# A change to a kernel

A Trainium2 kernel in raw Bass. Each change is traced through the code before it is run; then its result is given, and at the end why.

## The inputs

The reference program's inputs, by name, type and shape:

~~~text
x: float32 [1, 1024, 128]
ctx_1024: float32 [1, 6404, 128]
L0_attn_qkv_w: float32 [128, 384]
L0_attn_qkv_b: float32 [384]
L0_attn_proj_w: float32 [128, 128]
L0_attn_proj_b: float32 [128]
L0_ffn_gate_w: float32 [8, 128]
L0_ffn_w13_weight: float32 [8, 512, 128]
L0_ffn_w2_weight: float32 [8, 128, 256]
~~~

## The kernel

This version passes the check below. Parts that the changes do not touch are left out, as marked.

~~~python
import concourse.bass as bass
from concourse import mybir
from contextlib import ExitStack
P = 128
N = 1024
C = 128
H = 16
D = C // H
F = 6404
NE = 8
INTER = 256
TB = N // P
HALF = N // 2
HB = TB // 2
EPS = 1e-5
SCALE = float(D) ** -0.5
PARTS = 3
PAIRS = PARTS * D
MROW = PARTS * PAIRS
ONES = 0x3F803F80
GH = 4
NG = H // GH
VW = 32
KB = N // P
UNITS = 2 * NG
STEPS = UNITS * KB
UT = GH * HB
LEAD = 4
MAX_TILES = UNITS * UT
FB = F // P
FR = F - FB * P
CTX_CHUNKS = -(-(FB + 1) // 4)
CTX_EARLY = 5
CTX_LOADS = 5
XJ = FB + 1
XA = 2 * XJ
LAG = 3
WT_CHUNKS = NE + NE // 2
PROJ = (54, 3)
ACC = XJ + LAG
WT_FIRST, WT_EVERY = 10, 6
def max_tiles_at(n):
    first = UT + LEAD + 2 * n
    return range(min(first, MAX_TILES), min(first + 2, MAX_TILES))
def max_tile_of(t):
    u, i = divmod(t, UT)
    half, g = divmod(u, NG)
    return u, GH * g + i // HB, HB * half + i % HB
def context_chunk(c):
    blocks = range(4 * c, min(4 * c + 4, FB + 1))
    return blocks, 4 * c * P, min(4 * P, F - 4 * c * P)
def last_of_chunk(k):
    j = k % XJ
    return j % 4 == 3 or j == FB
def chunk_of(k):
    th, j = divmod(k, XJ)
    return CTX_CHUNKS * th + j // 4
def first_tile_of(c):
    return XJ * (c // CTX_CHUNKS) + 4 * (c % CTX_CHUNKS)
def weight_chunk_at(k):
    w = (k - WT_FIRST) // WT_EVERY
    return w if k >= WT_FIRST and (k - WT_FIRST) % WT_EVERY == 0 and w < WT_CHUNKS else None
def build(nc, x, ctx, qkv_w, qkv_b, proj_w, proj_b, gate_w, w13, w2, out, kept_k, kept_q):
# ... lines 64 to 68 left out
    ALU = mybir.AluOpType
    ACT = mybir.ActivationFunctionType
    AX = mybir.AxisListType
    stack = ExitStack()
    with stack:
        def sb(name, shape, dt, scope=stack):
            return scope.enter_context(nc.sbuf_tensor(name, shape, dt))
        def sem(name):
            return stack.enter_context(nc.semaphore(name))
# ... lines 78 to 90 left out
        stage = sb("stage", [P, 2, 512], f32)
# ... lines 92 to 99 left out
        att_T = sb("att_T", [P, HALF], f32, att)
# ... lines 101 to 112 left out
        k_rest = sb("k_rest", [P, N], f32, pre)
        q_rest = att_rows[:, :, :].rearrange("p t c -> p (t c)")
        pre.close()
        probs = sb("probs", [P, 2, GH, HALF], f32, att)
        o_T = sb("o_T", [P, 2, HALF], f32, att)
        att.close()
        cross_only = ExitStack()
        gelu = sb("gelu", [P, 2, HALF], f32, cross_only)
        hid = sb("hid", [P, 3, HALF], f32, cross_only)
        hid_hi = sb("hid_hi", [P, 3, HALF], f32r, cross_only)
        hid_lo = sb("hid_lo", [P, 3, HALF], f32r, cross_only)
        ctx_hi = sb("ctx_hi", [P, 2, 4 * C], f32r, cross_only)
        ctx_lo = sb("ctx_lo", [P, 2, 4 * C], f32r, cross_only)
        cross_only.close()
        experts_only = ExitStack()
        silu = sb("silu", [P, 2, HALF], f32, experts_only)
        act = sb("act", [P, 3, HALF], f32, experts_only)
        act_hi = sb("act_hi", [P, 4, HALF], f32r, experts_only)
        act_lo = sb("act_lo", [P, 4, HALF], f32r, experts_only)
        room = sb("room", [P, 1024], f32, experts_only)
        w13_T_hi = sb("w13_T_hi", [P, NE * 2 * INTER], f32r, experts_only)
        w13_T_lo = sb("w13_T_lo", [P, NE * 2 * INTER], f32r, experts_only)
        w2_T_hi = sb("w2_T_hi", [P, NE * 2 * C], f32r, experts_only)
        w2_T_lo = sb("w2_T_lo", [P, NE * 2 * C], f32r, experts_only)
        x1b_T_hi = sb("x1b_T_hi", [P, HALF], f32r, experts_only)
        x1b_T_lo = sb("x1b_T_lo", [P, HALF], f32r, experts_only)
        acc_T = sb("acc_T", [P, 2, HALF], f32, experts_only)
        router = sb("router", [P, 8, HB, NE], f32, experts_only)
        pair = sb("pair", [P, 2, HB * NE * NE], f32, experts_only)
        small = sb("small", [P, 4, HB], f32, experts_only)
        logits = sb("logits", [P, HB, NE], f32, experts_only)
        combine = sb("combine", [P, TB, NE], f32, experts_only)
        rows_only = ExitStack()
        w13_rows = sb("w13_rows", [P, 4 * NE, C], f32, rows_only)
        w2_rows = sb("w2_rows", [P, NE, INTER], f32, rows_only)
        rows_only.close()
        x2_T = sb("x2_T", [P, 2, HALF], f32, experts_only)
        x2_T_hi = sb("x2_T_hi", [P, 2, HALF], f32r, experts_only)
        x2_T_lo = sb("x2_T_lo", [P, 2, HALF], f32r, experts_only)
        experts_only.close()
        x1_T_hi = (x1a_T_hi, x1b_T_hi)
        x1_T_lo = (x1a_T_lo, x1b_T_lo)
        psum = stack.enter_context(nc.psum_tensor("psum", [P, 8, 512], f32))
        def pair_of_banks(n):
            b = 2 * (n % 2)
            return psum[:, b:b + 2, :].rearrange("p b c -> p (b c)")
        def score_bank(n):
            return psum[:, 4 + n % 3, :]
        pv_bank = psum[:, 7, :]
        acc_banks = (psum[:, 7, :], psum[:, 3, :])
        weight_bank = psum[:, 1, :]
        gate_up_banks = (psum[:, 4:6, :], psum[:, 6:8, :])
        down_banks = (psum[:, 1, :], psum[:, 3, :])
# ... lines 166 to 170 left out
        experts_here = sem("experts_here")
# ... lines 172 to 182 left out
        vec_ready = sem("vec_ready")
        vec_free = sem("vec_free")
# ... lines 185 to 191 left out
        pv_done = sem("pv_done")
# ... lines 193 to 197 left out
        xa_high = sem("xa_high")
        xa_low = (sem("xa_low_even"), sem("xa_low_odd"))
        xa_summed = sem("xa_summed")
        ctx_high = sem("ctx_high")
        ctx_low = sem("ctx_low")
        wt_ready = sem("wt_ready")
        wt_taken = sem("wt_taken")
        wt_split = sem("wt_split")
        acc_taken = sem("acc_taken")
        x2_split = sem("x2_split")
        shifted = sem("shifted")
        exp_ready = sem("exp_ready")
        gate_ready = sem("gate_ready")
        up_ready = sem("up_ready")
        moe_silu = sem("moe_silu")
        moe_act = sem("moe_act")
        act_high = sem("act_high")
        act_low = (sem("act_low_even"), sem("act_low_odd"))
        down_ready = sem("down_ready")
        down_taken = sem("down_taken")
        normed = sem("normed")
        stored = sem("stored")
        block = stack.enter_context(nc.Block())
        @block.sync
        def _(sp):
            def stack_k(heads, n):
                sp.wait_ge(stack_set, 2 * n + 1)
                sp.wait_ge(k_kept, 16 * PARTS)
                src = kept_k.rearrange("j d h t -> (j d) h t")[:, heads, :].rearrange("r h t -> r (h t)")
                src = src.unsqueeze(0).broadcast_to([PARTS] + list(src.shape))
                sp.dma_start(k_stack[0:MROW, heads, :].rearrange("r h t -> r (h t)"), src).then_inc(stacked[n], 16)
            def stack_q(half, heads, n):
                sp.wait_ge(stack_set, 2 * n + 2 if n < 2 else 5)
                sp.wait_ge(q_kept[half], 16 * PARTS)
                for a in range(PARTS):
                    src = kept_q[half, a][:, heads, :].rearrange("d h t -> d (h t)")
                    src = src.unsqueeze(0).broadcast_to([PARTS] + list(src.shape))
                    sp.dma_start(q_stack[PAIRS * a:PAIRS * (a + 1), half, heads, :].rearrange("r h t -> r (h t)"),
                                 src).then_inc(stacked[n], 16)
# ... lines 237 to 262 left out
            stack_q(1, slice(0, H), 2)
            sp.dma_start(ctx_rest[:, :], ctx[0, FB * P:F, :]).then_inc(ctx_rest_here, 16)
            sp.dma_start(wproj[:, :], proj_w).then_inc(proj_here, 16)
            sp.dma_start(bias_p[:, :], proj_b.partition_broadcast(P)).then_inc(proj_here, 16)
            sp.dma_start(gate_T[:, :], gate_w.rearrange("e c -> c e"), allow_slow_non_contiguous=True).then_inc(proj_here, 16)
            for u in range(UNITS):
                half, g = divmod(u, NG)
                sp.wait_ge(m_made, u + 1)
                for a in range(PARTS):
                    dst = q_stack[MROW + a:MROW + a + 1, half, GH * g:GH * (g + 1), :]
                    sp.dma_start(dst.rearrange("o h (b q) -> o (h b) q", q=P), m_parts[:, u % 2, a, :]).then_inc(m_rows, 16)
            sp.wait_ge(pv_done, STEPS)
            sp.dma_start(w13_rows[:, :, :], w13.rearrange("e (b p) c -> p (e b) c", p=P)).then_inc(experts_here, 16)
# ... lines 276 to 283 left out
        def _(pool):
            links = [0]
            def link(ins):
                links[0] += 1
                ins.then_inc(pool_chain, 1)
                pool.wait_ge(pool_chain, links[0])
            link(nc.gpsimd.memset(ident[:, :], 0.0))
            nc.gpsimd.affine_select(out=ident[:, :], in_=ident[:, :], compare_op=ALU.not_equal, fill=1.0, base=0,
                                    pattern=[[-1, P]], channel_multiplier=1).then_inc(ident_made, 1)
            pool.wait_ge(ident_made, 1)
            first, later = slice(0, GH), slice(GH, H)
            nc.gpsimd.memset(k_stack[64:P, first, :].bitcast(u32), ONES).then_inc(stack_set, 1)
            nc.gpsimd.memset(q_stack[64:P, 0, first, :].bitcast(u32), 0).then_inc(stack_set, 1)
            nc.gpsimd.memset(k_stack[64:P, later, :].bitcast(u32), ONES).then_inc(stack_set, 1)
            nc.gpsimd.memset(q_stack[64:P, 0, later, :].bitcast(u32), 0).then_inc(stack_set, 1)
            nc.gpsimd.memset(q_stack[64:P, 1, :, :].bitcast(u32), 0).then_inc(stack_set, 1)
            pool.wait_ge(stack_set, 5)
            for c in range(CTX_CHUNKS):
                _, col, width = context_chunk(c)
                pool.wait_ge(score_done, c + 1)
                nc.gpsimd.tensor_tensor(ctx_T_lo[:, col:col + width], stage[:, c % 2, 0:width],
                                        ctx_T_hi[:, col:col + width].bitcast(f32), ALU.subtract).then_inc(ctx_split, 1)
            pool.wait_ge(x_here, 16)
            pool.wait_ge(proj_here, 48)
            nc.gpsimd.tensor_tensor(pre_norm[:, :, :], x_rows[:, :, :],
                                    bias_p[:, :].unsqueeze(1).broadcast_to([P, TB, C]), ALU.add).then_inc(pre_bias, 1)
# ... lines 310 to 313 left out
            def low_rows(c):
                blocks, _, _ = context_chunk(c % CTX_CHUNKS)
                whole = [b for b in blocks if b < FB]
                cols = slice(0, C * len(whole))
                rows = ctx_rows[:, whole[0]:whole[-1] + 1, :].rearrange("p j c -> p (j c)")
                pool.wait_ge(ctx_high, c + 1)
                low = nc.gpsimd.tensor_tensor(ctx_lo[:, c % 2, cols], rows, ctx_hi[:, c % 2, cols].bitcast(f32), ALU.subtract)
                if blocks[-1] == FB:
                    link(low)
                    at = slice(C * len(whole), C * len(whole) + C)
                    low = nc.gpsimd.tensor_tensor(ctx_lo[0:FR, c % 2, at], ctx_rest[:, :],
                                                  ctx_hi[0:FR, c % 2, at].bitcast(f32), ALU.subtract)
                low.then_inc(ctx_low, 1)
                pool.wait_ge(ctx_low, c + 1)
            def low_weights(w):
                dst_hi, dst_lo, at = (w13_T_hi, w13_T_lo, w) if w < NE else (w2_T_hi, w2_T_lo, w - NE)
                cols = slice(512 * at, 512 * (at + 1))
                pool.wait_ge(wt_taken, w + 1)
                nc.gpsimd.tensor_tensor(dst_lo[:, cols], stage[:, w % 2, :], dst_hi[:, cols].bitcast(f32),
                                        ALU.subtract).then_inc(wt_split, 1)
                pool.wait_ge(wt_split, w + 1)
            pool.wait_ge(pv_done, STEPS)
            low_rows(0)
            for k in range(XA):
                if last_of_chunk(k) and k + 1 < XA:
                    low_rows(chunk_of(k) + 1)
                if k % 2 == 1:
                    rows = FR if k % XJ == FB else P
                    pool.wait_ge(xa_high, k + 1)
                    nc.gpsimd.tensor_tensor(hid_lo[0:rows, k % 3, :], hid[0:rows, k % 3, :],
                                            hid_hi[0:rows, k % 3, :].bitcast(f32), ALU.subtract).then_inc(xa_low[1], 1)
                    pool.wait_ge(xa_low[1], k // 2 + 1)
                w = weight_chunk_at(k)
                if w is not None:
                    low_weights(w)
            for u in range(0, 4 * NE, 2):
                pool.wait_ge(act_high, u + 1)
                if u >= 4:
                    pool.wait_ge(down_ready, u // 2 - 1)
                nc.gpsimd.tensor_tensor(act_lo[:, u % 4, :], act[:, u % 3, :], act_hi[:, u % 4, :].bitcast(f32),
                                        ALU.subtract).then_inc(act_low[0], 1)
        @block.scalar
        def _(sc):
            sc.wait_ge(vec_ready, 1)
            nc.scalar.copy(x_T[:, HALF:N], pair_of_banks(0)[:, HALF:N]).then_inc(x_T_half, 1)
            sc.wait_ge(wqkv_here, 48)
            for n, (parts, made, w) in enumerate(((k_parts, k_made, 1), (q_parts, q_made, 0))):
                sc.wait_ge(vec_ready, n + 2)
                nc.scalar.activation(parts[:, 0, :], pair_of_banks(n + 1), ACT.Identity,
                                     bias=bias_col[:, w:w + 1]).then_inc(made, 1)
            for n, (parts, made, left) in enumerate(((k_parts, k_made, k_rest[:, :]), (q_parts, q_made, q_rest))):
                sc.wait_ge(vec_free, n + 2)
                nc.scalar.copy(parts[:, 1, :], left).then_inc(made, 1)
            def take_context(c):
                _, col, width = context_chunk(c)
                sc.wait_ge(score_ready, c + 1)
                nc.scalar.copy(ctx_T_hi[:, col:col + width], score_bank(c)[:, 0:width])
                if c >= 2:
                    sc.wait_ge(ctx_split, c - 1)
                nc.scalar.copy(stage[:, c % 2, 0:width], score_bank(c)[:, 0:width]).then_inc(score_done, 1)
            for c in range(CTX_CHUNKS):
                take_context(c)
            def take_pv(u):
                sc.wait_ge(pv_done, KB * (u + 1))
                if u >= 2:
                    sc.wait_ge(o_read, u - 1)
                nc.scalar.copy(o_T[:, u % 2, :], pv_bank).then_inc(pv_taken, 1)
            for n in range(STEPS):
                for hh in range(GH):
                    i = CTX_CHUNKS + GH * n + hh
                    sc.wait_ge(score_ready, i + 1)
                    if n >= 2 and hh == 0:
                        sc.wait_ge(pv_done, n - 1)
                    nc.scalar.activation(probs[:, n % 2, hh, :], score_bank(i), ACT.Exp, scale=SCALE).then_inc(score_done, 1)
                if n and n % KB == 0:
                    take_pv(n // KB - 1)
            take_pv(UNITS - 1)
            def high(k):
                rows = FR if k % XJ == FB else P
                sc.wait_ge(xa_hid, k + 1)
                if k >= 3:
                    sc.wait_ge(xa_summed, k - 2)
                nc.scalar.copy(hid_hi[0:rows, k % 3, :], hid[0:rows, k % 3, :]).then_inc(xa_high, 1)
            def take_acc(th):
                sc.wait_ge(xa_summed, XJ * (th + 1))
                nc.scalar.copy(acc_T[:, th, :], acc_banks[th]).then_inc(acc_taken, 1)
            def router_exp(th):
                sc.wait_ge(shifted, th + 1)
                nc.scalar.activation(router[:, 1, :, :], router[:, 0, :, :], ACT.Exp).then_inc(exp_ready, 1)
            for k in range(XA):
                rows = FR if k % XJ == FB else P
                sc.wait_ge(xa_ready, k + 1)
                if k >= 2:
                    sc.wait_ge(xa_hid, k - 1)
                nc.scalar.activation(gelu[0:rows, k % 2, :], score_bank(k)[0:rows, :], ACT.Gelu_apprx_tanh).then_inc(xa_gelu, 1)
                if k:
                    high(k - 1)
                w = weight_chunk_at(k)
                if w is not None:
                    dst, at = (w13_T_hi, w) if w < NE else (w2_T_hi, w - NE)
                    sc.wait_ge(wt_ready, w + 1)
                    nc.scalar.copy(dst[:, 512 * at:512 * (at + 1)], weight_bank)
                    if w >= 2:
                        sc.wait_ge(wt_split, w - 1)
                    nc.scalar.copy(stage[:, w % 2, :], weight_bank).then_inc(wt_taken, 1)
                if k == ACC:
                    take_acc(0)
                if k == ACC + 14:
                    router_exp(0)
            high(XA - 1)
            take_acc(1)
            def high_act(u):
                sc.wait_ge(moe_act, u + 1)
                if u >= 4:
                    sc.wait_ge(down_ready, u // 2 - 1)
                nc.scalar.copy(act_hi[:, u % 4, :], act[:, u % 3, :]).then_inc(act_high, 1)
            for u in range(4 * NE):
                sc.wait_ge(gate_ready, u + 1)
                if u >= 2:
                    sc.wait_ge(moe_act, u - 1)
                nc.scalar.activation(silu[:, u % 2, :], gate_up_banks[u % 2][:, 0, :], ACT.Silu).then_inc(moe_silu, 1)
                if u:
                    high_act(u - 1)
                if u == 11:
                    router_exp(1)
            high_act(4 * NE - 1)
        @block.tensor
        def _(pe):
            mm = nc.tensor.matmul
            jobs = [0]
            def vec_slot():
                n = jobs[0]
                jobs[0] += 1
                if n >= 2:
                    pe.wait_ge(vec_free, n - 1)
                return pair_of_banks(n)
            def half_transposes(slot, src, th):
                for b in range(HB):
                    last = nc.tensor.transpose(slot[:, P * b:P * (b + 1)], src[:, HB * th + b, :], ident[:, :])
                last.then_inc(vec_ready, 1)
# ... lines 454 to 488 left out
            def max_tile(t):
                _, h, tb = max_tile_of(t)
                half, b = divmod(tb, HB)
                slot = vec_slot()
                for n in range(2):
                    last = mm(slot[:, HALF * n:HALF * (n + 1)], q_stack[:, half, h, P * b:P * (b + 1)],
                              k_stack[:, h, HALF * n:HALF * (n + 1)], start=True, stop=True)
                last.then_inc(vec_ready, 1)
            def max_rows(u, behind=0):
                slot = vec_slot()
                pe.wait_ge(vec_free, jobs[0] - 1 - behind)
                nc.tensor.transpose(slot[0:UT, 0:P], neg_max[:, u, :], ident[:, :]).then_inc(vec_ready, 1)
            def attend_rows(u):
                slot = vec_slot()
                pe.wait_ge(pv_taken, u + 1)
                for b in range(HB):
                    last = nc.tensor.transpose(slot[:, P * b:P * (b + 1)], o_T[:, u % 2, P * b:P * (b + 1)], ident[:, :])
                last.then_inc(vec_ready, 1)
            def scores(n, hh):
                u, kb = divmod(n, KB)
                half, g = divmod(u, NG)
                i = CTX_CHUNKS + GH * n + hh
                h = GH * g + hh
                pe.wait_ge(score_done, i - 2)
                mm(score_bank(i), k_stack[:, h, P * kb:P * (kb + 1)], q_stack[:, half, h, :],
                   start=True, stop=True).then_inc(score_ready, 1)
            def weighted_sums(n):
                u, kb = divmod(n, KB)
                g = u % NG
                if kb == 0 and n:
                    pe.wait_ge(pv_taken, u)
                pe.wait_ge(score_done, CTX_CHUNKS + GH * (n + 1))
                for hh in range(GH):
                    last = mm(pv_bank[VW * hh:VW * (hh + 1), :], v_strip[:, kb, GH * g + hh, :], probs[:, n % 2, hh, :],
                              start=(kb == 0), stop=(kb == KB - 1))
                last.then_inc(pv_done, 1)
            def attended_T(th):
                slot = vec_slot()
                pe.wait_ge(vec_free, jobs[0] - 1)
                half_transposes(slot, att_rows, th)
            def project(th):
                slot = vec_slot()
                pe.wait_ge(vec_free, jobs[0] - 1)
                pe.wait_ge(proj_here, 48)
                for b in range(HB):
                    last = mm(slot[:, C * b:C * (b + 1)], att_T[:, P * b:P * (b + 1)], wproj[:, :], start=True, stop=True)
                last.then_inc(vec_ready, 1)
            def rows_to_T(th, norms):
                slot = vec_slot()
                pe.wait_ge(normed, norms)
                half_transposes(slot, x_rows, th)
# ... lines 540 to 577 left out
            def cross(k):
                th, j = divmod(k, XJ)
                rows = FR if j == FB else P
                if j == 0:
                    pe.wait_ge(vec_free, x1_jobs[th])
                if k >= 3:
                    pe.wait_ge(xa_hid, k - 2)
                bank = score_bank(k)[0:rows, :]
                cs = slice(P * j, P * j + rows)
                mm(bank, ctx_T_hi[:, cs], x1_T_hi[th][:, :], start=True, stop=False)
                mm(bank, ctx_T_hi[:, cs], x1_T_lo[th][:, :], start=False, stop=False)
                mm(bank, ctx_T_lo[:, cs], x1_T_hi[th][:, :], start=False, stop=True).then_inc(xa_ready, 1)
            def cross_sum(k):
                th, j = divmod(k, XJ)
                c = chunk_of(k)
                rows = FR if j == FB else P
                if j % 4 == 0:
                    pe.wait_ge(ctx_low, c + 1)
                pe.wait_ge(xa_low[k % 2], k // 2 + 1)
                cs = slice(C * (j % 4), C * (j % 4 + 1))
                hi, lo = ctx_hi[0:rows, c % 2, cs], ctx_lo[0:rows, c % 2, cs]
                mm(acc_banks[th], hi, hid_hi[0:rows, k % 3, :], start=(j == 0), stop=False)
                mm(acc_banks[th], lo, hid_hi[0:rows, k % 3, :], start=False, stop=False)
                mm(acc_banks[th], hi, hid_lo[0:rows, k % 3, :], start=False, stop=(j == FB)).then_inc(xa_summed, 1)
            def weight_transposes(w):
                if w == 0:
                    pe.wait_ge(experts_here, 32)
                else:
                    pe.wait_ge(wt_taken, w)
                for n in range(4):
                    if w < NE:
                        src = w13_rows[:, 4 * w + n, :]
                    else:
                        src = w2_rows[:, 2 * (w - NE) + n // 2, P * (n % 2):P * (n % 2 + 1)]
                    last = nc.tensor.transpose(weight_bank[:, P * n:P * (n + 1)], src, ident[:, :])
                last.then_inc(wt_ready, 1)
            def crossed_rows(th):
                slot = vec_slot()
                pe.wait_ge(acc_taken, th + 1)
                for b in range(HB):
                    last = nc.tensor.transpose(slot[:, P * b:P * (b + 1)], acc_T[:, th, P * b:P * (b + 1)], ident[:, :])
                last.then_inc(vec_ready, 1)
            def router_logits(th):
                slot = vec_slot()
                pe.wait_ge(x2_split, th + 1)
                for b in range(HB):
                    last = mm(slot[:, NE * b:NE * (b + 1)], x2_T[:, th, P * b:P * (b + 1)], gate_T[:, :], start=True, stop=True)
                last.then_inc(vec_ready, 1)
# ... lines 626 to 652 left out
            def gate_up(u):
                m, ib = divmod(u, 2)
                th, e = divmod(m, NE)
                for n, (ready, read) in enumerate(((gate_ready, moe_silu), (up_ready, moe_act))):
                    if u >= 2:
                        pe.wait_ge(read, u - 1)
                    col = 2 * INTER * e + INTER * n + P * ib
                    hi, lo = w13_T_hi[:, col:col + P], w13_T_lo[:, col:col + P]
                    bank = gate_up_banks[u % 2][:, n, :]
                    mm(bank, hi, x2_T_hi[:, th, :], start=True, stop=False)
                    mm(bank, hi, x2_T_lo[:, th, :], start=False, stop=False)
                    mm(bank, lo, x2_T_hi[:, th, :], start=False, stop=True).then_inc(ready, 1)
            def down(m):
                e = m % NE
                for low in act_low:
                    pe.wait_ge(low, m + 1)
                if m == 1:
                    pe.wait_ge(acc_taken, 2)
                if m >= 2:
                    pe.wait_ge(down_taken, m - 1)
                for b in range(HB):
                    bank = down_banks[m % 2][:, C * b:C * (b + 1)]
                    for ib in range(2):
                        col = (2 * e + ib) * C
                        hi = act_hi[:, 2 * (m % 2) + ib, P * b:P * (b + 1)]
                        lo = act_lo[:, 2 * (m % 2) + ib, P * b:P * (b + 1)]
                        mm(bank, hi, w2_T_hi[:, col:col + C], start=(ib == 0), stop=False)
                        mm(bank, hi, w2_T_lo[:, col:col + C], start=False, stop=False)
                        last = mm(bank, lo, w2_T_hi[:, col:col + C], start=False, stop=(ib == 1))
                last.then_inc(down_ready, 1)
            pe.wait_ge(wt_split, WT_CHUNKS)
            for m in range(2 * NE):
                if m == NE:
                    pe.wait_ge(x2_split, 2)
                gate_up(2 * m)
                gate_up(2 * m + 1)
                if m == 0:
                    crossed_rows(1)
                if m:
                    down(m - 1)
# ... lines 693 to 698 left out
        def _(ve):
            V = nc.vector
            links, jobs = [0], [0]
            def link(ins):
                links[0] += 1
                ins.then_inc(chain, 1)
                ve.wait_ge(chain, links[0])
            def vec_slot():
                n = jobs[0]
                jobs[0] += 1
                ve.wait_ge(vec_ready, n + 1)
                return pair_of_banks(n)
            link(V.memset(v_strip[:, :, :, :], 0.0))
            V.memset(v_strip[:, :, :, D:D + 1], 1.0).then_inc(strips_set, 1)
            slot = vec_slot()
            V.tensor_copy(x_T[:, 0:HALF], slot[:, 0:HALF]).then_inc(vec_free, 1)
            ve.wait_ge(wqkv_here, 48)
            for parts, made, left, w in ((k_parts, k_made, k_rest[:, :], 1), (q_parts, q_made, q_rest, 0)):
                slot = vec_slot()
                ve.wait_ge(made, 1)
                V.scalar_tensor_tensor(out=left, in0=slot, scalar=bias_col[:, w:w + 1], in1=parts[:, 0, :],
                                       op0=ALU.add, op1=ALU.subtract).then_inc(vec_free, 1)
            for parts, made, left in ((k_parts, k_made, k_rest[:, :]), (q_parts, q_made, q_rest)):
                ve.wait_ge(made, 2)
                V.tensor_tensor(parts[:, 2, :], left, parts[:, 1, :], ALU.subtract).then_inc(made, 1)
            slot = vec_slot()
            ve.wait_ge(strips_set, 1)
            for kb in range(KB):
                last = V.tensor_tensor(v_strip[:, kb, :, 0:D], slot[:, C * kb:C * (kb + 1)].rearrange("p (h d) -> p h d", d=D),
                                       bias_v[:, :].rearrange("p (h d) -> p h d", d=D), ALU.add)
            last.then_inc(vec_free, 1)
            def row_max(t):
                slot = vec_slot()
                u, i = divmod(t, UT)
                V.tensor_reduce(neg_max[:, u, i:i + 1], slot, axis=AX.X, op=ALU.max, negate=True).then_inc(vec_free, 1)
            def split_max(u):
                slot = vec_slot()
                src = slot[0:UT, 0:P]
                if u >= 2:
                    ve.wait_ge(m_rows, 16 * PARTS * (u - 1))
                link(V.tensor_copy(m_parts[:, u % 2, 0, :], src))
                V.tensor_tensor(m_rest[:, u % 2, :], src, m_parts[:, u % 2, 0, :], ALU.subtract).then_inc(vec_free, 1)
                ve.wait_ge(vec_free, jobs[0])
                link(V.tensor_copy(m_parts[:, u % 2, 1, :], m_rest[:, u % 2, :]))
                V.tensor_tensor(m_parts[:, u % 2, 2, :], m_rest[:, u % 2, :], m_parts[:, u % 2, 1, :],
                                ALU.subtract).then_inc(m_made, 1)
            def divide(u):
                half, g = divmod(u, NG)
                slot = vec_slot()
                sums = slot[:, 0:HALF].rearrange("p (s w) -> p s w", w=VW)
                V.reciprocal(recip[:, u % 2, :].unsqueeze(2), sums[:, :, D:D + 1]).then_inc(o_read, 1)
                ve.wait_ge(o_read, u + 1)
                dst = att_rows[:, HB * half:HB * (half + 1), GH * D * g:GH * D * (g + 1)]
                over = recip[:, u % 2, :].rearrange("p (b h) -> p b h", h=GH).unsqueeze(3).broadcast_to([P, HB, GH, D])
                V.tensor_tensor(dst.rearrange("p b (h d) -> p b h d", d=D), sums[:, :, 0:D].rearrange("p (b h) d -> p b h d", h=GH),
                                over, ALU.mult).then_inc(vec_free, 1)
            def flat(rows, th):
                return rows[:, HB * th:HB * (th + 1), :].rearrange("p t c -> p (t c)")
            def norm_stats(th):
                for b in range(HB):
                    last = V.bn_stats(stats[:, b, :], pre_norm[:, HB * th + b, :])
                link(last)
                for b in range(HB):
                    last = V.bn_aggr(mean_var[:, b, :], stats[:, b, :])
                link(last)
            def norm_root():
                var, r, t, t2 = (norm_s[:, i, :] for i in range(4))
                link(V.tensor_scalar(var, mean_var[:, :, 1], EPS, None, ALU.add))
                link(V.tensor_scalar(r.bitcast(i32), var.bitcast(i32), -0.5, float(0x5F3759DF), ALU.mult, ALU.add))
                for _ in range(3):
                    link(V.scalar_tensor_tensor(out=t, in0=r, scalar=-0.5, in1=r, op0=ALU.mult, op1=ALU.mult))
                    link(V.tensor_tensor(t2, t, var, ALU.mult))
                    link(V.scalar_tensor_tensor(out=r, in0=t2, scalar=1.5, in1=r, op0=ALU.add, op1=ALU.mult))
            def norm_apply(th):
                for b in range(HB):
                    tb = HB * th + b
                    last = V.tensor_scalar(x_rows[:, tb, :], pre_norm[:, tb, :], mean_var[:, b, 0:1], norm_s[:, 1, b:b + 1],
                                           ALU.subtract, ALU.mult)
                last.then_inc(normed, 1)
            def take_attended():
                slot = vec_slot()
                V.tensor_copy(att_T[:, :], slot[:, 0:HALF]).then_inc(vec_free, 1)
            def add_projected(th):
                slot = vec_slot()
                ve.wait_ge(pre_bias, 1)
                V.tensor_tensor(flat(pre_norm, th), slot[:, 0:HALF], flat(pre_norm, th), ALU.add).then_inc(vec_free, 1)
                ve.wait_ge(vec_free, jobs[0])
            def split_x1(th):
                slot = vec_slot()
                link(V.tensor_copy(x1_T_hi[th][:, :], slot[:, 0:HALF]))
                V.tensor_tensor(x1_T_lo[th][:, :], slot[:, 0:HALF], x1_T_hi[th][:, :].bitcast(f32), ALU.subtract).then_inc(vec_free, 1)
            for t in range(UT):
                row_max(t)
# ... lines 792 to 816 left out
            def add_crossed(th):
                slot = vec_slot()
                V.tensor_tensor(flat(pre_norm, th), slot[:, 0:HALF], flat(x_rows, th), ALU.add).then_inc(vec_free, 1)
                ve.wait_ge(vec_free, jobs[0])
            def split_x2(th):
                slot = vec_slot()
                V.tensor_copy(x2_T[:, th, :], slot[:, 0:HALF]).then_inc(vec_free, 1)
                ve.wait_ge(vec_free, jobs[0])
                link(V.tensor_copy(x2_T_hi[:, th, :], x2_T[:, th, :]))
                V.tensor_tensor(x2_T_lo[:, th, :], x2_T[:, th, :], x2_T_hi[:, th, :].bitcast(f32), ALU.subtract).then_inc(x2_split, 1)
            def over_e(a):
                return a.unsqueeze(2).broadcast_to([P, HB, NE])
            sh, ex, sc, masked, sel, wt = (router[:, i, :, :] for i in range(6))
            groups, rank4, rank8 = router[:, 6, :, 0:4], router[:, 6, :, 4:8], router[:, 7, :, :]
            def route_shift():
                slot = vec_slot()
                V.tensor_copy(logits[:, :, :], slot[:, 0:HB * NE].rearrange("p (t e) -> p t e", e=NE)).then_inc(vec_free, 1)
                ve.wait_ge(vec_free, jobs[0])
                link(V.tensor_reduce(small[:, 0, :], logits[:, :, :], axis=AX.X, op=ALU.max))
                V.tensor_tensor(sh, logits[:, :, :], over_e(small[:, 0, :]), ALU.subtract).then_inc(shifted, 1)
            def rank(dst, val, lt, n):
                gt = pair[:, 0, 0:HB * n * n].rearrange("p (t j i) -> p t j i", j=n, i=n)
                ge = pair[:, 1, 0:HB * n * n].rearrange("p (t j i) -> p t j i", j=n, i=n)
                vi = val.unsqueeze(2).broadcast_to([P, HB, n, n])
                vj = val.unsqueeze(3).broadcast_to([P, HB, n, n])
                V.tensor_tensor(gt, vi, vj, ALU.is_gt)
                link(V.tensor_tensor(ge, vi, vj, ALU.is_ge))
                link(V.tensor_tensor(ge, ge, lt.unsqueeze(1).broadcast_to([P, HB, n, n]), ALU.mult))
                link(V.tensor_tensor(gt, gt, ge, ALU.max))
                link(V.tensor_reduce(dst, gt, axis=AX.X, op=ALU.add))
            def route_groups(th):
                ve.wait_ge(exp_ready, th + 1)
                link(V.tensor_reduce(small[:, 1, :], ex, axis=AX.X, op=ALU.add))
                link(V.reciprocal(small[:, 2, :], small[:, 1, :]))
                link(V.tensor_tensor(sc, ex, over_e(small[:, 2, :]), ALU.mult))
                link(V.tensor_tensor(groups, sc[:, :, 0::2], sc[:, :, 1::2], ALU.max))
                ve.wait_ge(masks_made, 2)
                rank(rank4, groups, lt4[:, :, :], 4)
                link(V.tensor_scalar(groups, rank4, 2.0, None, ALU.is_lt))
                link(V.tensor_tensor(masked.rearrange("p t (g o) -> p t g o", o=2), sc.rearrange("p t (g o) -> p t g o", o=2),
                                     groups.unsqueeze(3).broadcast_to([P, HB, 4, 2]), ALU.mult))
            def route_experts(th):
                rank(rank8, masked, lt8[:, :, :], NE)
                link(V.tensor_scalar(sel, rank8, 2.0, None, ALU.is_lt))
                link(V.tensor_tensor(wt, masked, sel, ALU.mult))
                link(V.tensor_reduce(small[:, 3, :], wt, axis=AX.X, op=ALU.add))
                link(V.reciprocal(small[:, 0, :], small[:, 3, :]))
                link(V.tensor_tensor(combine[:, HB * th:HB * (th + 1), :], wt, over_e(small[:, 0, :]), ALU.mult))
            def high_rows(c):
                blocks, _, _ = context_chunk(c % CTX_CHUNKS)
                whole = [b for b in blocks if b < FB]
                rows = ctx_rows[:, whole[0]:whole[-1] + 1, :].rearrange("p j c -> p (j c)")
                if c >= 2:
                    ve.wait_ge(xa_summed, first_tile_of(c - 1))
                copy = V.tensor_copy(ctx_hi[:, c % 2, 0:C * len(whole)], rows)
                if blocks[-1] == FB:
                    at = C * len(whole)
                    copy = V.tensor_copy(ctx_hi[0:FR, c % 2, at:at + C], ctx_rest[:, :])
                copy.then_inc(ctx_high, 1)
            def low(k):
                rows = FR if k % XJ == FB else P
                ve.wait_ge(xa_high, k + 1)
                V.tensor_tensor(hid_lo[0:rows, k % 3, :], hid[0:rows, k % 3, :], hid_hi[0:rows, k % 3, :].bitcast(f32),
                                ALU.subtract).then_inc(xa_low[0], 1)
            ve.wait_ge(pv_done, STEPS)
            high_rows(0)
            for k in range(XA):
                rows = FR if k % XJ == FB else P
                ve.wait_ge(xa_gelu, k + 1)
                if k >= 3:
                    ve.wait_ge(xa_low[(k - 3) % 2], (k - 3) // 2 + 1)
                V.tensor_tensor(hid[0:rows, k % 3, :], gelu[0:rows, k % 2, :], score_bank(k)[0:rows, :], ALU.mult).then_inc(xa_hid, 1)
                if k % 2 == 1:
                    low(k - 1)
                if last_of_chunk(k) and k + 1 < XA:
                    high_rows(chunk_of(k) + 1)
                if k == 1:
# ... lines 894 to 914 left out
                if k == ACC + 9:
                    split_x2(0)
                if k == ACC + 12:
                    route_shift()
                if k == ACC + 17:
                    route_groups(0)
                if k == ACC + 20:
                    route_experts(0)
            def hidden(u):
                ve.wait_ge(moe_silu, u + 1)
                ve.wait_ge(up_ready, u + 1)
                if u >= 3:
                    ve.wait_ge(act_low[(u - 3) % 2], (u - 3) // 2 + 1)
                V.tensor_tensor(act[:, u % 3, :], silu[:, u % 2, :], gate_up_banks[u % 2][:, 1, :],
                                ALU.mult).then_inc(moe_act, 1)
            def low_act(u):
                ve.wait_ge(act_high, u + 1)
                V.tensor_tensor(act_lo[:, u % 4, :], act[:, u % 3, :], act_hi[:, u % 4, :].bitcast(f32),
                                ALU.subtract).then_inc(act_low[1], 1)
            def add_expert(m):
                th, e = divmod(m, NE)
                ve.wait_ge(down_ready, m + 1)
                if e:
                    ve.wait_ge(down_taken, m)
                for b in range(HB):
                    tb = HB * th + b
                    base = pre_norm if e else x_rows
                    last = V.scalar_tensor_tensor(out=pre_norm[:, tb, :], in0=down_banks[m % 2][:, C * b:C * (b + 1)],
                                                  scalar=combine[:, tb, e:e + 1], in1=base[:, tb, :], op0=ALU.mult, op1=ALU.add)
                last.then_inc(down_taken, 1)
            for m in range(2 * NE):
                hidden(2 * m)
                if m:
                    low_act(2 * m - 1)
                hidden(2 * m + 1)
                if m == 0:
                    add_crossed(1)
                    norm_stats(1)
                if m:
                    add_expert(m - 1)
                if m == 1:
                    norm_root()
                if m == 2:
# ... lines 958 to 964 left out
                if m == 7:
                    route_experts(1)
                if m == NE + 1:
                    ve.wait_ge(down_taken, NE)
                    norm_stats(0)
                if m == NE + 2:
                    norm_root()
                if m == NE + 3:
                    norm_apply(0)
            low_act(4 * NE - 1)
            add_expert(2 * NE - 1)
            ve.wait_ge(down_taken, 2 * NE)
            norm_stats(1)
            norm_root()
            norm_apply(1)
_INS = ['x', 'ctx_1024', 'L0_attn_qkv_w', 'L0_attn_qkv_b', 'L0_attn_proj_w', 'L0_attn_proj_b', 'L0_ffn_gate_w',
        'L0_ffn_w13_weight', 'L0_ffn_w2_weight']
def kernel(**inputs):
    import numpy as _np
    import concourse.bacc as _bacc
    from concourse import mybir as _mybir
    from concourse.bass_utils import run_bass_kernel_spmd as _run
    nc = _bacc.Bacc("TRN2", target_bir_lowering=False, num_devices=1)
    arrays, args = {}, []
    for name in _INS:
        a = _np.ascontiguousarray(inputs[name])
        arrays[f"in_{name}"] = a
        args.append(nc.dram_tensor(f"in_{name}", a.shape, _mybir.dt.from_np(a.dtype), kind="ExternalInput").ap())
    args.append(nc.dram_tensor("out_0", (1, N, C), _mybir.dt.float32, kind="ExternalOutput").ap())
    args.append(nc.dram_tensor("kept_k", (PARTS, D, H, N), _mybir.dt.bfloat16, kind="Internal").ap())
    args.append(nc.dram_tensor("kept_q", (2, PARTS, D, H, HALF), _mybir.dt.bfloat16, kind="Internal").ap())
# ... lines 996 to 999 left out
~~~

## The check

Each version is built for the chip and then run in the instruction-level simulator with its race detector on. The run must end, and the outputs must be finite and agree with the reference within bounds. A version can fail by a data race, a semaphore race, a deadlock, NaN or inf, wrong values, a read of memory that it has not written, or a refusal by the build. The simulator fills memory that was never written with NaN and refuses most reads of bytes that still belong to an earlier tile. The race detector takes semaphore waits and drains, with what follows from them, as order. Queue order serves between TensorE's matmuls and transposes, except in the row-tile case below; on another engine it does not order a compute instruction's write after an earlier compute instruction's read, whatever the distance. It also counts as data races, when nothing orders them, two engines on one PSUM bank and 32-partition quadrant, reads included; two matmuls from different row tiles of one tiling mode into one bank and quadrant; and two Pool instructions in which different Q7 cores both read or both write the same 16 partitions, the cores being counted from each operand's start partition. A wait on an engine's compute instruction covers its earlier compute instructions. Most reads of SBUF or PSUM bytes last written under another tensor's name are refused, padding included.

## Change 1, to the kernel above

~~~diff
--- before.py
+++ after.py
@@ -34,7 +34,7 @@
 CTX_LOADS = 5
 XJ = FB + 1
 XA = 2 * XJ
-LAG = 3
+LAG = 4
 WT_CHUNKS = NE + NE // 2
 PROJ = (54, 3)
 ACC = XJ + LAG
@@ -119,21 +119,18 @@
         cross_only = ExitStack()
         gelu = sb("gelu", [P, 2, HALF], f32, cross_only)
         hid = sb("hid", [P, 3, HALF], f32, cross_only)
-        hid_hi = sb("hid_hi", [P, 3, HALF], f32r, cross_only)
-        hid_lo = sb("hid_lo", [P, 3, HALF], f32r, cross_only)
+        hid_hi = sb("hid_hi", [P, 4, HALF], f32r, cross_only)
+        hid_lo = sb("hid_lo", [P, 4, HALF], f32r, cross_only)
         ctx_hi = sb("ctx_hi", [P, 2, 4 * C], f32r, cross_only)
         ctx_lo = sb("ctx_lo", [P, 2, 4 * C], f32r, cross_only)
         cross_only.close()
         experts_only = ExitStack()
-        silu = sb("silu", [P, 2, HALF], f32, experts_only)
-        act = sb("act", [P, 3, HALF], f32, experts_only)
-        act_hi = sb("act_hi", [P, 4, HALF], f32r, experts_only)
-        act_lo = sb("act_lo", [P, 4, HALF], f32r, experts_only)
-        room = sb("room", [P, 1024], f32, experts_only)
+        silu = sb("silu", [P, 3, HALF], f32, experts_only)
+        act = sb("act", [P, 4, HALF], f32, experts_only)
+        room = sb("room", [P, 10, HALF], f32, experts_only)
         w13_T_hi = sb("w13_T_hi", [P, NE * 2 * INTER], f32r, experts_only)
         w13_T_lo = sb("w13_T_lo", [P, NE * 2 * INTER], f32r, experts_only)
-        w2_T_hi = sb("w2_T_hi", [P, NE * 2 * C], f32r, experts_only)
-        w2_T_lo = sb("w2_T_lo", [P, NE * 2 * C], f32r, experts_only)
+        w2_T = sb("w2_T", [P, NE * 2 * C], f32, experts_only)
         x1b_T_hi = sb("x1b_T_hi", [P, HALF], f32r, experts_only)
         x1b_T_lo = sb("x1b_T_lo", [P, HALF], f32r, experts_only)
         acc_T = sb("acc_T", [P, 2, HALF], f32, experts_only)
@@ -142,11 +139,11 @@
         small = sb("small", [P, 4, HB], f32, experts_only)
         logits = sb("logits", [P, HB, NE], f32, experts_only)
         combine = sb("combine", [P, TB, NE], f32, experts_only)
+        x2_T = sb("x2_T", [P, 2, HALF], f32, experts_only)
         rows_only = ExitStack()
         w13_rows = sb("w13_rows", [P, 4 * NE, C], f32, rows_only)
         w2_rows = sb("w2_rows", [P, NE, INTER], f32, rows_only)
         rows_only.close()
-        x2_T = sb("x2_T", [P, 2, HALF], f32, experts_only)
         x2_T_hi = sb("x2_T_hi", [P, 2, HALF], f32r, experts_only)
         x2_T_lo = sb("x2_T_lo", [P, 2, HALF], f32r, experts_only)
         experts_only.close()
@@ -211,8 +208,6 @@
         up_ready = sem("up_ready")
         moe_silu = sem("moe_silu")
         moe_act = sem("moe_act")
-        act_high = sem("act_high")
-        act_low = (sem("act_low_even"), sem("act_low_odd"))
         down_ready = sem("down_ready")
         down_taken = sem("down_taken")
         normed = sem("normed")
@@ -325,13 +320,12 @@
                                                   ctx_hi[0:FR, c % 2, at].bitcast(f32), ALU.subtract)
                 low.then_inc(ctx_low, 1)
                 pool.wait_ge(ctx_low, c + 1)
-            def low_weights(w):
-                dst_hi, dst_lo, at = (w13_T_hi, w13_T_lo, w) if w < NE else (w2_T_hi, w2_T_lo, w - NE)
-                cols = slice(512 * at, 512 * (at + 1))
-                pool.wait_ge(wt_taken, w + 1)
-                nc.gpsimd.tensor_tensor(dst_lo[:, cols], stage[:, w % 2, :], dst_hi[:, cols].bitcast(f32),
+            def low_weights(e):
+                cols = slice(2 * INTER * e, 2 * INTER * (e + 1))
+                pool.wait_ge(wt_taken, e + 1)
+                nc.gpsimd.tensor_tensor(w13_T_lo[:, cols], stage[:, e % 2, :], w13_T_hi[:, cols].bitcast(f32),
                                         ALU.subtract).then_inc(wt_split, 1)
-                pool.wait_ge(wt_split, w + 1)
+                pool.wait_ge(wt_split, e + 1)
             pool.wait_ge(pv_done, STEPS)
             low_rows(0)
             for k in range(XA):
@@ -340,18 +334,12 @@
                 if k % 2 == 1:
                     rows = FR if k % XJ == FB else P
                     pool.wait_ge(xa_high, k + 1)
-                    nc.gpsimd.tensor_tensor(hid_lo[0:rows, k % 3, :], hid[0:rows, k % 3, :],
-                                            hid_hi[0:rows, k % 3, :].bitcast(f32), ALU.subtract).then_inc(xa_low[1], 1)
+                    nc.gpsimd.tensor_tensor(hid_lo[0:rows, k % 4, :], hid[0:rows, k % 3, :],
+                                            hid_hi[0:rows, k % 4, :].bitcast(f32), ALU.subtract).then_inc(xa_low[1], 1)
                     pool.wait_ge(xa_low[1], k // 2 + 1)
                 w = weight_chunk_at(k)
-                if w is not None:
+                if w is not None and w < NE:
                     low_weights(w)
-            for u in range(0, 4 * NE, 2):
-                pool.wait_ge(act_high, u + 1)
-                if u >= 4:
-                    pool.wait_ge(down_ready, u // 2 - 1)
-                nc.gpsimd.tensor_tensor(act_lo[:, u % 4, :], act[:, u % 3, :], act_hi[:, u % 4, :].bitcast(f32),
-                                        ALU.subtract).then_inc(act_low[0], 1)
         @block.scalar
         def _(sc):
             sc.wait_ge(vec_ready, 1)
@@ -391,9 +379,9 @@
             def high(k):
                 rows = FR if k % XJ == FB else P
                 sc.wait_ge(xa_hid, k + 1)
-                if k >= 3:
-                    sc.wait_ge(xa_summed, k - 2)
-                nc.scalar.copy(hid_hi[0:rows, k % 3, :], hid[0:rows, k % 3, :]).then_inc(xa_high, 1)
+                if k >= 4:
+                    sc.wait_ge(xa_summed, k - 3)
+                nc.scalar.copy(hid_hi[0:rows, k % 4, :], hid[0:rows, k % 3, :]).then_inc(xa_high, 1)
             def take_acc(th):
                 sc.wait_ge(xa_summed, XJ * (th + 1))
                 nc.scalar.copy(acc_T[:, th, :], acc_banks[th]).then_inc(acc_taken, 1)
@@ -410,33 +398,27 @@
                     high(k - 1)
                 w = weight_chunk_at(k)
                 if w is not None:
-                    dst, at = (w13_T_hi, w) if w < NE else (w2_T_hi, w - NE)
                     sc.wait_ge(wt_ready, w + 1)
-                    nc.scalar.copy(dst[:, 512 * at:512 * (at + 1)], weight_bank)
-                    if w >= 2:
-                        sc.wait_ge(wt_split, w - 1)
-                    nc.scalar.copy(stage[:, w % 2, :], weight_bank).then_inc(wt_taken, 1)
+                    if w < NE:
+                        nc.scalar.copy(w13_T_hi[:, 512 * w:512 * (w + 1)], weight_bank)
+                        if w >= 2:
+                            sc.wait_ge(wt_split, w - 1)
+                        nc.scalar.copy(stage[:, w % 2, :], weight_bank).then_inc(wt_taken, 1)
+                    else:
+                        nc.scalar.copy(w2_T[:, 512 * (w - NE):512 * (w - NE + 1)], weight_bank).then_inc(wt_taken, 1)
                 if k == ACC:
                     take_acc(0)
                 if k == ACC + 14:
                     router_exp(0)
             high(XA - 1)
             take_acc(1)
-            def high_act(u):
-                sc.wait_ge(moe_act, u + 1)
-                if u >= 4:
-                    sc.wait_ge(down_ready, u // 2 - 1)
-                nc.scalar.copy(act_hi[:, u % 4, :], act[:, u % 3, :]).then_inc(act_high, 1)
             for u in range(4 * NE):
                 sc.wait_ge(gate_ready, u + 1)
-                if u >= 2:
-                    sc.wait_ge(moe_act, u - 1)
-                nc.scalar.activation(silu[:, u % 2, :], gate_up_banks[u % 2][:, 0, :], ACT.Silu).then_inc(moe_silu, 1)
-                if u:
-                    high_act(u - 1)
+                if u >= 3:
+                    sc.wait_ge(moe_act, u - 2)
+                nc.scalar.activation(silu[:, u % 3, :], gate_up_banks[u % 2][:, 0, :], ACT.Silu).then_inc(moe_silu, 1)
                 if u == 11:
                     router_exp(1)
-            high_act(4 * NE - 1)
         @block.tensor
         def _(pe):
             mm = nc.tensor.matmul
@@ -596,9 +578,9 @@
                 pe.wait_ge(xa_low[k % 2], k // 2 + 1)
                 cs = slice(C * (j % 4), C * (j % 4 + 1))
                 hi, lo = ctx_hi[0:rows, c % 2, cs], ctx_lo[0:rows, c % 2, cs]
-                mm(acc_banks[th], hi, hid_hi[0:rows, k % 3, :], start=(j == 0), stop=False)
-                mm(acc_banks[th], lo, hid_hi[0:rows, k % 3, :], start=False, stop=False)
-                mm(acc_banks[th], hi, hid_lo[0:rows, k % 3, :], start=False, stop=(j == FB)).then_inc(xa_summed, 1)
+                mm(acc_banks[th], hi, hid_hi[0:rows, k % 4, :], start=(j == 0), stop=False)
+                mm(acc_banks[th], lo, hid_hi[0:rows, k % 4, :], start=False, stop=False)
+                mm(acc_banks[th], hi, hid_lo[0:rows, k % 4, :], start=False, stop=(j == FB)).then_inc(xa_summed, 1)
             def weight_transposes(w):
                 if w == 0:
                     pe.wait_ge(experts_here, 32)
@@ -664,23 +646,18 @@
                     mm(bank, lo, x2_T_hi[:, th, :], start=False, stop=True).then_inc(ready, 1)
             def down(m):
                 e = m % NE
-                for low in act_low:
-                    pe.wait_ge(low, m + 1)
+                pe.wait_ge(moe_act, 2 * m + 2)
                 if m == 1:
                     pe.wait_ge(acc_taken, 2)
                 if m >= 2:
                     pe.wait_ge(down_taken, m - 1)
                 for b in range(HB):
-                    bank = down_banks[m % 2][:, C * b:C * (b + 1)]
                     for ib in range(2):
-                        col = (2 * e + ib) * C
-                        hi = act_hi[:, 2 * (m % 2) + ib, P * b:P * (b + 1)]
-                        lo = act_lo[:, 2 * (m % 2) + ib, P * b:P * (b + 1)]
-                        mm(bank, hi, w2_T_hi[:, col:col + C], start=(ib == 0), stop=False)
-                        mm(bank, hi, w2_T_lo[:, col:col + C], start=False, stop=False)
-                        last = mm(bank, lo, w2_T_hi[:, col:col + C], start=False, stop=(ib == 1))
+                        last = mm(down_banks[m % 2][:, C * b:C * (b + 1)], act[:, 2 * (m % 2) + ib, P * b:P * (b + 1)],
+                                  w2_T[:, (2 * e + ib) * C:(2 * e + ib + 1) * C], start=(ib == 0), stop=(ib == 1))
                 last.then_inc(down_ready, 1)
-            pe.wait_ge(wt_split, WT_CHUNKS)
+            pe.wait_ge(wt_split, NE)
+            pe.wait_ge(wt_taken, WT_CHUNKS)
             for m in range(2 * NE):
                 if m == NE:
                     pe.wait_ge(x2_split, 2)
@@ -876,7 +853,7 @@
             def low(k):
                 rows = FR if k % XJ == FB else P
                 ve.wait_ge(xa_high, k + 1)
-                V.tensor_tensor(hid_lo[0:rows, k % 3, :], hid[0:rows, k % 3, :], hid_hi[0:rows, k % 3, :].bitcast(f32),
+                V.tensor_tensor(hid_lo[0:rows, k % 4, :], hid[0:rows, k % 3, :], hid_hi[0:rows, k % 4, :].bitcast(f32),
                                 ALU.subtract).then_inc(xa_low[0], 1)
             ve.wait_ge(pv_done, STEPS)
             high_rows(0)
@@ -921,16 +898,13 @@
                 if k == ACC + 20:
                     route_experts(0)
             def hidden(u):
+                m, ib = divmod(u, 2)
                 ve.wait_ge(moe_silu, u + 1)
                 ve.wait_ge(up_ready, u + 1)
-                if u >= 3:
-                    ve.wait_ge(act_low[(u - 3) % 2], (u - 3) // 2 + 1)
-                V.tensor_tensor(act[:, u % 3, :], silu[:, u % 2, :], gate_up_banks[u % 2][:, 1, :],
+                if m >= 2:
+                    ve.wait_ge(down_ready, m - 1)
+                V.tensor_tensor(act[:, 2 * (m % 2) + ib, :], silu[:, u % 3, :], gate_up_banks[u % 2][:, 1, :],
                                 ALU.mult).then_inc(moe_act, 1)
-            def low_act(u):
-                ve.wait_ge(act_high, u + 1)
-                V.tensor_tensor(act_lo[:, u % 4, :], act[:, u % 3, :], act_hi[:, u % 4, :].bitcast(f32),
-                                ALU.subtract).then_inc(act_low[1], 1)
             def add_expert(m):
                 th, e = divmod(m, NE)
                 ve.wait_ge(down_ready, m + 1)
@@ -944,8 +918,6 @@
                 last.then_inc(down_taken, 1)
             for m in range(2 * NE):
                 hidden(2 * m)
-                if m:
-                    low_act(2 * m - 1)
                 hidden(2 * m + 1)
                 if m == 0:
                     add_crossed(1)
@@ -971,7 +943,6 @@
                     norm_root()
                 if m == NE + 3:
                     norm_apply(0)
-            low_act(4 * NE - 1)
             add_expert(2 * NE - 1)
             ve.wait_ge(down_taken, 2 * NE)
             norm_stats(1)
~~~

### Trace

**Step 1. The hunks.**
- `LAG` 3→4, so `ACC = XJ + LAG` goes 54→55.
- `hid_hi`, `hid_lo` go from 3 to 4 slots; `hid` stays at 3.
- `silu` 2→3 slots, `act` 3→4; `act_hi`, `act_lo` go; `room` is resized; `w2_T_hi`, `w2_T_lo` become one f32 `w2_T`.
- `x2_T` moves in front of `rows_only`.
- Semaphores `act_high`, `act_low` go.
- Pool: `low_weights` serves only w < 8; its expert loop goes.
- Scalar: `high` uses `k % 4` with a later wait; weight chunks 8 to 11 take one copy; `high_act` goes.
- PE: `cross_sum` indexes `k % 4`; `down` becomes plain f32; the expert gate waits `wt_split` 8 and `wt_taken` 12.
- Vector: `low` indexes `k % 4`; `hidden` waits `down_ready`; `low_act` goes.

**Step 2. Overlay bytes.** Per partition, the cross phase takes 4096 + 6144 + 8192 + 8192 + 4096 + 4096 = 34816 (was 30720). The experts' prefix takes `silu` 6144 + `act` 8192 + `room` 20480 = 34816. So `w13_T_hi` begins exactly where `ctx_lo` ends, and nothing written during the cross loop lies on cross buffers. After that, `w13_T` 32768 and `w2_T` 8192 end at 75776 (was 79872); `x1b`, `acc_T` and the router group follow, `combine` ends at 87488, and `x2_T` ends at 91584. The rows begin at 91584, as before, so the top does not grow.

**Step 3. Do the x2 splits hit unread weight rows?** `x2_T_hi` and `x2_T_lo` now cover the first 8192 bytes of the rows, which is 16 blocks of 512, the blocks of w = 0 to 3. Those are transposed at steps 10, 16, 22 and 28. `split_x2(0)` runs at step 64 after a `vec_ready` from a later PE job. Later transposes read only higher blocks. `x2_T` itself overlays no rows now.

**Step 4. Attention tensors under the new map.** ctx_lo now covers offsets 30720 to 34816, and Pool writes it right after `pv_done`. `o_T`, `att_T` and possibly others are still used then. The declarations in front of `att_T` are left out, so the exact overlap cannot be formed. No printed line shows a conflict.

**Step 5. hid_hi and hid_lo slots.** Can `high(4)` overwrite slot 0 while tile 0 is in use? It waits `xa_summed, k - 3` = 1, tile 0's last matmul. A middle trip: k = 50 waits 47, tile 46, slot 2, and 50 % 4 = 2. The last: k = 101 waits 98, tile 97, slot 1, agreeing. The low writers wait `xa_high, k + 1`, which follows the same wait, so `hid_lo` is covered. `hid` at k waits `xa_low[(k - 3) % 2]`, and that low itself waited for the scalar read. All orders close.

**Step 6. Does LAG = 4 close a cycle?** The PE loop is left out; `cross_sum(k - LAG)` beside `cross(k)` is the evident use. `cross_sum(k-4)` needs low k-4, made by Vector at step k-3 or by Pool. `high(k-1)` needs tile k-5, summed at PE step k-1. Neither needs a later PE step.

`high_rows` is the tight place. At k = 7 it builds chunk 2 and waits `first_tile_of(1)` = 4, that is tile 3, summed at PE step 7; `cross(7)` has already run. At k = 50 the chunk is short (tiles 48 to 50): chunk 13 waits `first_tile_of(12)` = 48, so tile 47, which PE now sums at step 51, after `cross(51)`. Is that a deadlock? `cross(51)` waits `xa_hid` 49, which Vector has met at step 48, and `vec_free` at `x1_jobs[1]`, the split of the second half. Tile 47 needs Pool's low at step 47, whose `low_rows(12)` needs Vector's step 47, done.

What remains is whether Vector's `split_x1(1)` is before the `high_rows` call of step 50. Its site is in left-out lines. `PROJ = (54, 3)` suggests the first few cross steps, and the printed `if k == 1:` opens that chain. Nothing printed points to step 50. At k = 54, chunk 14 waits 51, tile 50, PE step 54: met.

**Step 7. The shifted ACC.** `take_acc(0)` at scalar step 55 waits `xa_summed` 51, tile 50 at PE step 54. `router_exp(0)` at 69 follows `route_shift` at 67. The last offset, 75, is below 102. Weight chunks at 58, 64, 70 wait only for `wt_taken` and `wt_ready`, so no loop through Vector forms. The second half's first sum reaches bank 3 at step 55, while the later half-slot jobs use bank 0 or 2 only.

**Step 8. Weights.** For w = 7, Pool's `low_weights(7)` at step 52 raises `wt_split` to 8, matching `wait_ge(wt_split, NE)`. For w = 8 to 11 the scalar copy raises `wt_taken` to 12, and PE waits for that. `w2_T` is therefore written under its own name before `down(0)`. Column check: chunk `at`, block n is expert 2·at + n//2, half n%2, so (2e + ib)·C. Bank 1 has been read before `down` reuses it.

**Step 9. Plain f32 down.** Stationary `act` [128, 128], moving `w2_T` [128, 128], f32 into PSUM; the kernel uses f32 operands in `project` in the same way. Each group ends before the next `start` in the bank. The Trainium skill's PSUM page says a start clears the bank's bits, not data, so finished groups survive.

**Step 10. Expert slots.** m = 0 and 1 fill `act` 0 to 3. At m = 2 `hidden(4)` waits `down_ready` 1, so `down(0)` has read slots 0 and 1. At m = 15 it waits 14, `down(13)`, same slots 2 and 3. `down(m)` waits `moe_act` 2m + 2, both halves. `silu` at u = 3 waits `moe_act` 1, slot 0 read; u = 31 waits 29, tile 28, slot 1, agreeing.

Is there a cycle? PE at m runs `gate_up(2m)`, `gate_up(2m+1)`, `down(m-1)`; `hidden(2m)` needs `down(m-2)`, issued one round earlier. `down(m-1)` needs `hidden(2m-1)` and `add_expert(m-3)`, both earlier. None closes.

**Step 11. New aliasing of expert buffers.** `silu[2]` lies on `hid[0]`, and `act[2:4]` on `hid_hi[0:2]`. Scalar begins the experts after `take_acc(1)`, which waits `xa_summed` 102; that covers every cross read through the lows. Vector's `act` write waits `moe_silu`, which follows. Every read there comes after a write under the new name.

**Step 12. Removed waits.** The old `act_low` wait protected `act` from split readers that no longer exist; `down_ready` replaces it. The gate and up banks keep `moe_silu` and `moe_act`. Pool needs no expert role.

**Step 13. Forecast.** The riskiest new access is the wait at step 50 for tile 47, now summed at PE step 51; `pe.wait_ge(xa_hid, k - 2)` there asks only 49, so it proceeds. The residual doubt is the left-out placement of the second x1 split and of the attention buffers. A pass is expected.

Verdict before the run: it passes the check (chance of passing: 86 in 100).

### Result

The version passed the check.

## Why change 1 passed

A near version failed with a data race:

~~~text
RaceCondition: Single-core race (core 0)
WRITE(att_T) without proper synchronization with prior op WRITE(w13_rows) that updates experts_here to 16, but this WRITE only waited on experts_here >= 0. The prior op is SDMA packets on HWDGE queue of SP (qSPDynamicHW) engines 0,1,2,3,4,5,6,7,8,9,10,11,12,13,14,15 (#57 on engine 0).
[cut]
~~~

From that version to this one:

~~~diff
--- before.py
+++ after.py
@@ -140,9 +140,9 @@
         logits = sb("logits", [P, HB, NE], f32, experts_only)
         combine = sb("combine", [P, TB, NE], f32, experts_only)
+        x2_T = sb("x2_T", [P, 2, HALF], f32, experts_only)
         rows_only = ExitStack()
         w13_rows = sb("w13_rows", [P, 4 * NE, C], f32, rows_only)
         w2_rows = sb("w2_rows", [P, NE, INTER], f32, rows_only)
         rows_only.close()
-        x2_T = sb("x2_T", [P, 2, HALF], f32, experts_only)
         x2_T_hi = sb("x2_T_hi", [P, 2, HALF], f32r, experts_only)
         x2_T_lo = sb("x2_T_lo", [P, 2, HALF], f32r, experts_only)
~~~

The easiest place to break is the start of `w13_rows`. SP issues its load after only `sp.wait_ge(pv_done, STEPS)`, while the last attention work still has `att_T` to write, likely by `take_attended`'s `V.tensor_copy(att_T[:, :], slot[:, 0:HALF])`. That load must therefore lie off `att_T`.

Measured from the start of the experts' tensors, the smaller weights end at 75776 bytes instead of 79872, and `combine` at 87488 instead of 91584. With `x2_T` still declared after `rows_only`, `w13_rows` would begin at 87488, 4096 bytes lower than in the passing kernel. The near version's message shows the outcome: `WRITE(att_T)` unordered with `WRITE(w13_rows)`, the write having waited only on `experts_here >= 0`. The only differing line places `x2_T = sb("x2_T", [P, 2, HALF], f32, experts_only)` in front of `rows_only`. Its 4096 bytes return the rows to 91584, where the old kernel had them. `x2_T` takes the lower bytes and is written by `split_x2`, from step 64 on, after the attention work.

The rule is the checker's: two writes to the same bytes, other than by two of TensorE's matmuls or transposes, need an order from waits or drains. The base of the attention tensors is in left-out lines, so the overlap itself rests on the message.

On a chip. No chip run of this version is shown, and a pass in the simulator leaves that open.

The trace in hindsight. The forecast was right. Step 2 holds the deciding sum, "The rows begin at 91584, as before", but uses it only for the space limit. Step 4 considers `ctx_lo` against the attention tensors, not the `w13_rows` load against `att_T`, and step 13 names the step 50 wait as the riskiest access, so the real risk was never asked about. Step 4 rests on left-out declarations; steps 6 and 7 rest on the left-out PE loop and the unseen call of `split_x1(1)`. The result settles in the simulator that no deadlock arises from tile 47 being summed at step 51, and that the attention overlays raise no race.

To carry over. When a change shrinks buffers in an overlaid SBUF scope, recompute where each later tensor starts, and check every early DMA into it against older tensors that are still written after the DMA's only wait.
